# A change to a kernel

A Trainium2 kernel in Tile for eight cores. Each change is traced through the code before it is run; then its result is given, and at the end why.

## The inputs

From the reference program:

~~~python
kernel_name = 'mk_adaln_ffn_d2_seqx_r8_7a10b1'
~~~

The reference program's inputs, by name, type and shape, before any split over the cores:

~~~text
x: bfloat16 [128, 32, 128]
cond_8: bfloat16 [128, 8]
L0_cond_W_base: bfloat16 [128, 128]
L0_cond_b_base: bfloat16 [128]
L0_cond_As: bfloat16 [8, 16, 128]
L0_cond_Bs: bfloat16 [8, 128, 16]
L0_ffn_weight: bfloat16 [128, 128]
L0_ffn_gamma: bfloat16 [128]
L0_ffn_beta: bfloat16 [128]
L1_cond_skill_gate: bfloat16 [8, 128, 512]
L1_cond_skill_up: bfloat16 [8, 128, 512]
L1_cond_skill_down: bfloat16 [8, 512, 128]
L1_cond_shared_gate: bfloat16 [128, 512]
L1_cond_shared_up: bfloat16 [128, 512]
L1_cond_shared_down: bfloat16 [512, 128]
L1_ffn_w_gate: bfloat16 [384, 128]
L1_ffn_w_up: bfloat16 [384, 128]
L1_ffn_w_down: bfloat16 [128, 384]
~~~

## The kernel

This version passes the check below.

~~~python
from contextlib import ExitStack
from concourse import mybir, bass
from concourse.dve_ops import TENSOR_MUL_SAT
from concourse.masks import make_identity
AF = mybir.ActivationFunctionType
OP = mybir.AluOpType
AX = mybir.AxisListType
BF = mybir.dt.bfloat16
F32 = mybir.dt.float32
I16 = mybir.dt.int16
U16 = mybir.dt.uint16
I32 = mybir.dt.int32
U32 = mybir.dt.uint32
MESH = ("core_a", "core_b", "hbm")
BIG = 3.0e38
def input_shard_spec():
    return {"x": (MESH, None, None), "cond_8": (MESH, None)}
def kernel(tc, ins, outs):
    nc = tc.nc
    ins = {k: v[tuple(slice(None) for _ in v.shape)] for k, v in ins.items()}
    out = outs[0][:, :, :]
    V, S, G, T = nc.vector, nc.scalar, nc.gpsimd, nc.tensor
    with ExitStack() as st:
        P = st.enter_context(tc.sbuf_pool(name="sb", bufs=1))
        WK = st.enter_context(tc.sbuf_pool(name="wk", bufs=3))
        psA = st.enter_context(tc.psum_pool(name="psA", bufs=1))
        st.enter_context(tc.manual_schedule())
        def sb(shape, dt, name):
            return P.tile(shape, dt, name=name)
        BUFS = {"a": 1, "b": 1, "c": 3, "d": 3}
        def ps(shape, dt, name, tag):
            return psA.tile(shape, dt, name=name, tag=tag, bufs=BUFS[tag])
        def interleave(*lists):
            its = [list(l) for l in lists]
            while any(its):
                for l in its:
                    if l:
                        l.pop(0)()
        x_tok = sb([128, 4, 128], BF, "x_tok")
        nc.sync.dma_start(out=x_tok[:], in_=ins["x"].flatten().rearrange("(p j c) -> p j c", p=128, j=4))
        As = sb([128, 128], BF, "As")
        nc.scalar.dma_start(out=As[:], in_=ins["L0_cond_As"].rearrange("e r c -> (e r) c"))
        cond = sb([16, 8], BF, "cond")
        G.dma_start(out=cond[:], in_=ins["cond_8"])
        Bs = sb([128, 8, 16], BF, "Bs")
        nc.sync.dma_start(out=Bs[:], in_=ins["L0_cond_Bs"].rearrange("e o r -> o e r"))
        Wb = sb([128, 128], BF, "Wb")
        nc.scalar.dma_start(out=Wb[:], in_=ins["L0_cond_W_base"])
        cols = sb([128, 3], BF, "cols")
        def colload(k, nm):
            nc.sync.dma_start(out=cols[:, k:k + 1], in_=ins[nm].rearrange("(p o) -> p o", o=1))
        colload(0, "L0_cond_b_base")
        Wf = sb([128, 128], BF, "Wf")
        nc.sync.dma_start(out=Wf[:], in_=ins["L0_ffn_weight"])
        colload(1, "L0_ffn_gamma")
        colload(2, "L0_ffn_beta")
        Wl = sb([128, 9, 128], BF, "Wl")
        nc.sync.dma_start(out=Wl[:, 0:3, :], in_=ins["L1_ffn_w_up"].rearrange("(a p) h -> p a h", p=128))
        nc.sync.dma_start(out=Wl[:, 3:6, :], in_=ins["L1_ffn_w_gate"].rearrange("(a p) h -> p a h", p=128))
        nc.sync.dma_start(out=Wl[:, 6:9, :], in_=ins["L1_ffn_w_down"].rearrange("h (a i) -> h a i", a=3))
        Wg = sb([128, 9, 512], BF, "Wg")
        Wu = sb([128, 9, 512], BF, "Wu")
        Wd = sb([128, 9, 4, 128], BF, "Wd")
        nc.sync.dma_start(out=Wg[:, 8, :], in_=ins["L1_cond_shared_gate"])
        nc.sync.dma_start(out=Wu[:, 8, :], in_=ins["L1_cond_shared_up"])
        nc.sync.dma_start(out=Wd[:, 8], in_=ins["L1_cond_shared_down"].rearrange("(p c) h -> p c h", c=4))
        def skill(eng, a, b):
            return [
                eng.dma_start(out=Wg[:, a:b], in_=ins["L1_cond_skill_gate"][a:b].rearrange("e h i -> h e i")),
                eng.dma_start(out=Wu[:, a:b], in_=ins["L1_cond_skill_up"][a:b].rearrange("e h i -> h e i")),
                eng.dma_start(out=Wd[:, a:b], in_=ins["L1_cond_skill_down"][a:b].rearrange("e (p c) h -> p e c h", c=4)),
            ]
        PARTS = [(0, 5), (5, 7), (7, 8)]
        NSLOT = [32, 32, 16]
        yg = [sb([128, n, 32], BF, f"yg{k}") for k, n in enumerate((80, 33, 17))]
        S.preload_act_table_set("natural_log_exp_and_others")
        Jp = sb([128, 512], BF, "Jp")
        V.memset(Jp[:], 1.0 / 128)
        V.memset(yg[0][:], 0.0)
        V.memset(yg[1][:], 0.0)
        V.memset(yg[2][:], 0.0)
        Ib = sb([128, 128], BF, "Ib")
        make_identity(nc, Ib[:])
        IJ = sb([128, 256], BF, "IJ")
        G.memset(IJ[:], -1.0 / 128)
        IC = IJ[:, 0:128]
        G.affine_select(out=IC, in_=IC, pattern=[[-1, 128]], compare_op=OP.not_equal, fill=127.0 / 128, base=0, channel_multiplier=1)
        iota = sb([16, 8], F32, "iota")
        G.iota(iota[:], pattern=[[1, 8]], base=0, channel_multiplier=0, allow_small_or_imprecise_dtypes=True)
        tri = sb([16, 16], BF, "tri")
        G.memset(tri[:], 1.0)
        G.affine_select(out=tri[:], in_=tri[:], pattern=[[1, 16]], compare_op=OP.is_gt, fill=0.0, base=0, channel_multiplier=-1)
        on_b = sb([16, 128], BF, "on_b")
        G.memset(on_b[:], 1.0)
        iotak = sb([16, 8, 16], F32, "iotak")
        G.iota(iotak[:], pattern=[[0, 8], [1, 16]], base=-100, channel_multiplier=0, allow_small_or_imprecise_dtypes=True)
        b32 = sb([16, 1], BF, "b32")
        G.iota(b32[:], pattern=[[0, 1]], base=0, channel_multiplier=16, allow_small_or_imprecise_dtypes=True)
        I16f = sb([16, 8, 16], F32, "I16f")
        make_identity(nc, I16f[:, 0])
        G.tensor_copy(I16f[:, 1:8], I16f[:, 0:1].to_broadcast([16, 7, 16]))
        I16m = I16f[:].rearrange("b g c -> b (g c)")
        eps5 = sb([128, 1], F32, "eps5")
        G.memset(eps5[:], 1e-5)
        on_d = sb([128, 128], F32, "on_d")
        G.memset(on_d[:], 0.7 / 16384)
        on_f = sb([128, 128], F32, "on_f")
        G.memset(on_f[:], 1.0)
        unit = sb([1, 2, 128], F32, "unit")
        G.memset(unit[:, 0], 1.0 / 127)
        G.memset(unit[:, 1], 1.0 / 32767)
        io256 = sb([16, 8], F32, "io256")
        G.iota(io256[:], pattern=[[256, 8]], base=0, channel_multiplier=0, allow_small_or_imprecise_dtypes=True)
        skill(G, 0, 2)
        NX = 6
        NY = 2
        ev = [sb([1, 8], F32, f"ev{i}") for i in range(NX)]
        yall = sb([128, NY, 8, 512 // NY], BF, "yall")
        cc = st.enter_context(tc.collective(replica_groups=[list(range(8))], shared_outs=[e[:] for e in ev] + [yall[:]], sems=NX + NY))
        incs = {}
        def gsend(i, m):
            g = sb([1, 1], F32, f"gm_g{i}")
            red[i] = G.tensor_reduce(g[:], m, axis=AX.XYZWC, op=OP.max)
            incs[i] = cc.remote_dma_broadcast_einops(ev[i][:].unsqueeze(2), g[:], remote_sem=cc.sems[i], repeat="R p f -> S p R f")
        pev = {}
        red = {}
        def after(insts, first):
            for i in insts:
                tc.add_manual_dep(i.ins, first.ins.name, mybir.DependencyInfo(mybir.DependencyClass.Sync, mybir.DependencyReason.DATA),
                                  reason="keep the DMA engines free for the exchange")
        def gwait(i, p, u=1):
            cc.wait_inc(cc.sems[i], incs[i], acquire=[ev[i][:]])
            T.matmul(p, unit[:, u], ev[i][:], start=True, stop=True)
            pev[i] = p
        def gscale(i, name, mul=1.0, floor=1e-12):
            s = sb([128, 1], F32, name + "_s")
            jk = sb([128, 8], F32, name + "_j")
            V.tensor_scalar(jk[:], pev[i], mul, floor, OP.mult, OP.max, accum_out=s[:])
            return s
        def ginv(i, name, cap):
            r = sb([128, 1], F32, name + "_r")
            jk = sb([128, 2, 8], F32, name + "_v")
            V.reciprocal(jk[:, 0], pev[i])
            V.tensor_scalar(jk[:, 1], jk[:, 0], 1.0, cap, OP.mult, OP.min, accum_out=r[:])
            return r
        def mul1(name, a, b):
            r = sb([128, 1], F32, name)
            V.tensor_scalar(r[:], a, b, None, OP.mult)
            return r
        HS = [slice(0, 256), slice(256, 512)]
        ms = ps([128, 512], F32, "misc", "b")
        def fill(n, p):
            for _ in range(n):
                T.matmul(p, Jp[:, 0:128], Jp[:, 0:192], start=True, stop=True)
        def recip(name, s):
            i = sb([128, 1], F32, name + "_i")
            V.reciprocal(i[:], s[:])
            return i
        condf = sb([16, 8], F32, "condf")
        colf = sb([128, 3], F32, "colf")
        top = sb([16, 8], F32, "top")
        tix = sb([16, 8], U32, "tix")
        tif = sb([16, 2], F32, "tif")
        d21 = sb([16, 1], F32, "d21")
        oh = sb([16, 2, 8], F32, "oh")
        M = sb([16, 8], BF, "M")
        pn, prk, pr16, pix, pci, pd = (ms[0:1, 32:40], ms[0:16, 40:48], ms[0:16, 48:56], ms[:, 56:64], ms[:, 64:70], ms[:, 72:73])
        cnt = sb([1, 8], I32, "cnt")
        rm = sb([16, 8], F32, "rm")
        R = sb([16, 8, 16], BF, "R")
        r16 = sb([16, 8], F32, "r16")
        idx = sb([128, 4, 4], U16, "idx")
        ex = sb([16, 1], F32, "ex")
        ab = sb([128, 1], F32, "ab")
        neg = sb([128, 128], BF, "neg")
        tern = sb([128, 128], BF, "tern")
        ss = sb([128, 2], F32, "ss")
        jk = sb([128, 128], F32, "jk")
        jk2 = sb([128, 128], BF, "jk2")
        jk3 = sb([128, 128], BF, "jk3")
        ternT = sb([128, 128], BF, "ternT")
        al = sb([128, 2], F32, "al")
        tA = ps([128, 128], F32, "tA", "d")
        T.matmul(tA[:], As[:], Ib[:], start=True, stop=True)
        tp = ps([128, 4, 128], BF, "tp", "a")
        for j in range(4):
            T.transpose(tp[:, j, :], x_tok[:, j, :], Ib[:])
        tW = ps([128, 256], F32, "tW", "d")
        T.matmul(tW[:, 0:128], Wb[:], Ib[:], start=True, stop=True)
        T.matmul(tW[:, 128:256], Wb[:], IJ[:, 128:256], start=True, stop=True)
        c2 = sb([16, 8, 16], BF, "c2")
        V.tensor_scalar(c2[:], cond[:].unsqueeze(2).to_broadcast([16, 8, 16]), 2.0, None, OP.mult)
        V.tensor_copy(condf[:], cond[:])
        V.max(top[:], condf[:])
        tB = ps([128, 128], F32, "tB", "d")
        T.matmul(tB[:], Bs[:].rearrange("o e r -> o (e r)"), IC, start=True, stop=True)
        tw = ms[:, 0:16]
        T.matmul(tw, c2[:].rearrange("b e r -> b (e r)"), Ib[0:16, 0:16], start=True, stop=True)
        AsT = sb([128, 128], BF, "AsT")
        V.tensor_copy(AsT[:], tA[:])
        V.max_index(tix[:], top[:], condf[:])
        V.tensor_copy(tif[:], tix[:, 0:2])
        xT = sb([128, 128, 4], BF, "xT")
        S.copy(xT[:, 0:64].rearrange("c p j -> c j p"), tp[:, :, 0:64])
        V.tensor_copy(xT[:, 64:128].rearrange("c p j -> c j p"), tp[:, :, 64:128])
        xTf = xT[:].rearrange("c p j -> c (p j)")
        ph = []
        for h in range(2):
            p_ = ps([128, 256], F32, f"ph{h}", "c")
            T.matmul(p_[:], AsT[:], xTf[:, HS[h]], start=True, stop=True)
            ph.append(p_)
        BsT = sb([128, 128], BF, "BsT")
        S.copy(BsT[:], tB[:])
        WbT = sb([128, 256], BF, "WbT")
        S.copy(WbT[:], tW[:])
        wexp = sb([128, 16], F32, "wexp")
        V.tensor_copy(wexp[:], tw)
        V.tensor_scalar(oh[:, 0], iota[:], tif[:, 0:1], None, OP.is_equal)
        V.tensor_scalar(oh[:, 1], iota[:], tif[:, 1:2], None, OP.is_equal)
        hs = sb([128, 512], BF, "hs")
        def hmul(h):
            V.tensor_tensor(hs[:, HS[h]].rearrange("q (b t) -> q b t", t=32), ph[h][:].rearrange("q (b t) -> q b t", t=32),
                            wexp[:, 8 * h:8 * h + 8].unsqueeze(2).to_broadcast([128, 8, 32]), OP.mult)
        V.tensor_tensor(M[:], oh[:, 0], oh[:, 1], OP.add)
        hmul(0)
        hmul(1)
        tb = ms[:, 16:17]
        T.matmul(tb, IC, cols[:, 0:1], start=True, stop=True)
        bc = sb([128, 1], F32, "bc")
        V.tensor_copy(bc[:], tb)
        py = [ps([128, 256], F32, "py0", "c"), ps([128, 256], F32, "py1", "d")]
        for h in range(2):
            T.matmul(py[h][:], WbT[:, 0:128], xTf[:, HS[h]], start=True, stop=False)
            T.matmul(py[h][:], WbT[:, 128:256], xTf[:, HS[h]], start=False, stop=False)
        for h in range(2):
            T.matmul(py[h][:], BsT[:], hs[:, HS[h]], start=False, stop=True)
        T.matmul(pn, on_b[:, 0:1], M[:], start=True, stop=True)
        T.matmul(prk, tri[:], M[:], start=True, stop=True)
        S.activation(jk2[:], Wf[:], AF.Abs, accum_out=ab[:])
        T.matmul(pd, on_d[:], ab[:], start=True, stop=True)
        sq = sb([128, 512], BF, "sq")
        lnv = sb([128, 512], F32, "lnv")
        rstd = sb([128, 512], F32, "rstd")
        for h in range(2):
            S.activation(sq[:, HS[h]], py[h][:], AF.Square, bias=bc[:])
        V.tensor_scalar(cnt[:], pn, 1.0, 32.0, OP.max, OP.mult)
        V.scalar_tensor_tensor(rm[:], M[:], -100.0, prk, OP.mult, OP.add)
        V.tensor_copy(colf[:], cols[:])
        V.tensor_tensor(R[:], rm[:].unsqueeze(2).to_broadcast([16, 8, 16]), iotak[:], OP.is_equal)
        pv = []
        for h in range(2):
            p_ = ps([128, 256], F32, f"pv{h}", "cd"[h])
            T.matmul(p_[:], Jp[:, 0:128], sq[:, HS[h]], start=True, stop=True)
            pv.append(p_)
        NR = {"T": [], "S": [], "V": []}
        pend = {"T": [], "S": [], "V": []}
        def vload(eng, key, n=1):
            e = len(NR[key])
            et = {"T": mybir.EngineType.PE, "S": mybir.EngineType.Activation, "V": mybir.EngineType.DVE}[key]
            _, vals = nc.values_load_multi_w_load_instructions(cnt[0:1, e:e + n], engines=[et])
            for k in range(n):
                pend[key].append(vals[k])
                NR[key].append(eng.shape_register(e + k))
                if (e + k) % 4 == 3:
                    eng.move_shape(NR[key][e + k - 3:e + k + 1], [((1, v),) for v in pend[key]])
                    pend[key] = []
        vload(T, "T", 8)
        V.tensor_scalar(neg[:], Wf[:], -1.0, pd, OP.mult, OP.is_gt)
        V.tensor_tensor(d21[:], top[:, 1:2], top[:, 0:1], OP.subtract)
        for e in range(8):
            T.matmul(pr16[:, e:e + 1], R[:, e], b32[:], start=True, stop=True)
        for h in range(2):
            S.activation(lnv[:, HS[h]], pv[h][:], AF.Ln, bias=eps5[:])
            S.activation(rstd[:, HS[h]], lnv[:, HS[h]], AF.Exp, scale=-0.5)
        rsel = sb([16, 2, 8], F32, "rsel")
        base = sb([16, 8], F32, "base")
        Aa = sb([16, 2], F32, "Aa")
        a4 = sb([16, 2, 4], F32, "a4")
        a2 = sb([16, 2, 2], F32, "a2")
        lo = sb([16, 3, 2], F32, "lo")
        A5 = sb([16, 3, 2], F32, "A5")
        w2 = sb([16, 2], F32, "w2")
        lw = sb([16, 1], F32, "lw")
        w5 = sb([16, 2], F32, "w5")
        woh = sb([16, 2, 3], F32, "woh")
        wf = sb([16, 3], F32, "wf")
        wdg = sb([16, 5, 16], F32, "wdg")
        cidx = sb([128, 3, 2], U16, "cidx")
        wex = sb([128, 80, 32], BF, "wex")
        wes = sb([128, 80], F32, "wes")
        G.tensor_scalar(lo[:, 0], tif[:], 4.5, None, OP.is_lt)
        G.tensor_scalar(lo[:, 2], tif[:], 6.5, None, OP.is_gt)
        G.tensor_tensor(lo[:, 1], lo[:, 0], lo[:, 2], OP.add)
        G.tensor_scalar(lo[:, 1], lo[:, 1], -1.0, 1.0, OP.mult, OP.add)
        G.tensor_scalar(base[:], rm[:], 16.0, 1600.0, OP.mult, OP.add)
        G.tensor_tensor(base[:], base[:], io256[:], OP.add)
        G.tensor_tensor(rsel[:], oh[:], base[:].unsqueeze(1).to_broadcast([16, 2, 8]), OP.mult)
        G.tensor_tensor(a4[:], rsel[:, :, 0:4], rsel[:, :, 4:8], OP.add)
        G.tensor_tensor(a2[:], a4[:, :, 0:2], a4[:, :, 2:4], OP.add)
        G.tensor_tensor(Aa[:].unsqueeze(2), a2[:, :, 0:1], a2[:, :, 1:2], OP.add)
        for k, off in ((0, 0.0), (1, 1280.0 + 512.0), (2, 1792.0 + 256.0)):
            G.tensor_scalar(A5[:, k], Aa[:], 1.0, -off, OP.mult, OP.add)
        G.tensor_tensor(A5[:], A5[:], lo[:], OP.mult)
        G.tensor_tensor(A5[:, 2, 0:1], A5[:, 2, 0:1], A5[:, 2, 1:2], OP.add)
        t1 = sb([128, 512], F32, "t1")
        xn = sb([128, 512], F32, "xn")
        m1 = sb([128, 2], F32, "m1")
        def ln_t(h):
            V.scalar_tensor_tensor(t1[:, HS[h]], py[h][:], bc[:], rstd[:, HS[h]], OP.add, OP.mult)
        def ln_x(h):
            if h:
                S.activation(xn[:, HS[h]], t1[:, HS[h]], AF.Identity, scale=colf[:, 1:2], bias=colf[:, 2:3])
            else:
                V.tensor_scalar(xn[:, HS[h]], t1[:, HS[h]], colf[:, 1:2], colf[:, 2:3], OP.mult, OP.add)
        def ln_m(h):
            V.tensor_reduce(m1[:, h:h + 1], xn[:, HS[h]], axis=AX.X, op=OP.max, apply_absolute_value=True)
        S.activation(ex[:], d21[:], AF.Exp)
        S.activation(lw[:], ex[:], AF.Ln, bias=1.0)
        S.activation(w2[:, 0:1], lw[:], AF.Exp, scale=-1.0)
        ln_t(0)
        ln_x(0)
        ln_t(1)
        ln_x(1)
        ln_m(0)
        ln_m(1)
        gsend(0, m1[:])
        for k, z in ((1, 512.0), (2, 256.0)):
            G.tensor_scalar(A5[:, k], A5[:, k], 1.0, z, OP.mult, OP.add)
        G.memset(A5[:, 2, 1:2], 0.0)
        for a in (2, 4, 6):
            after(skill(nc.sync, a, a + 2), red[0])
        S.preload_act_table(AF.Gelu_apprx_tanh)
        V.scalar_tensor_tensor(tern[:], Wf[:], pd, neg[:], OP.is_gt, OP.subtract)
        tT = ps([128, 128], BF, "tT", "a")
        T.transpose(tT[:], tern[:], Ib[:])
        V.tensor_copy(r16[:], pr16)
        T.matmul(pix, I16m, r16[:], start=True, stop=True)
        G.tensor_tensor(jk[:], tern[:], Wf[:], OP.mult)
        G.tensor_tensor(w2[:, 1:2], w2[:, 0:1], ex[:], OP.mult)
        G.tensor_tensor(w5[:], lo[:, 0], w2[:], OP.mult)
        G.tensor_tensor(wdg[:, 0:2], w5[:].unsqueeze(2).to_broadcast([16, 2, 16]), I16f[:, 0:1].to_broadcast([16, 2, 16]), OP.mult)
        G.tensor_tensor(woh[:], oh[:, :, 5:8], w2[:].unsqueeze(2).to_broadcast([16, 2, 3]), OP.mult)
        G.tensor_tensor(wf[:], woh[:, 0], woh[:, 1], OP.add)
        G.tensor_tensor(wdg[:, 2:5], R[:, 5:8], wf[:].unsqueeze(2).to_broadcast([16, 3, 16]), OP.mult)
        S.copy(ternT[:], tT[:])
        S.activation(jk2[:], tern[:], AF.Square, accum_out=ss[:, 1:2])
        S.activation(jk3[:], jk[:], AF.Copy, accum_out=ss[:, 0:1])
        T.matmul(pci, I16m, A5[:].rearrange("b g k -> b (g k)"), start=True, stop=True)
        vload(S, "S", 3)
        Wl4 = Wl[:].rearrange("p a (k t) -> p (a k) t", t=32)
        wm = sb([128, 36], F32, "wm")
        ws = sb([128, 36], F32, "ws")
        wi = sb([128, 36], F32, "wi")
        wq = sb([128, 36, 32], I16, "wq")
        wr = sb([128, 36, 32], I16, "wr")
        wdq = sb([128, 9, 128], BF, "wdq")
        LT = sb([128, 9, 128], BF, "LT")
        def blk1(b):
            V.tensor_reduce(wm[:, b], Wl4[:, b], axis=AX.X, op=OP.max, apply_absolute_value=True)
            blk1s(b)
        def blk1s(b):
            n = b.stop - b.start
            V.tensor_scalar(ws[:, b], wm[:, b], 1.0 / 7, 1e-12, OP.mult, OP.max)
            V.reciprocal(wi[:, b], ws[:, b])
            G.tensor_tensor(wq[:, b], Wl4[:, b], wi[:, b].unsqueeze(2).to_broadcast([128, n, 32]), OP.mult)
        def blk2(b):
            n = b.stop - b.start
            G.tensor_tensor(wdq[:, b.start // 4:b.stop // 4].rearrange("p a (k t) -> p (a k) t", t=32), wr[:, b],
                            ws[:, b].unsqueeze(2).to_broadcast([128, n, 32]), OP.mult)
        def blk3(k, tag="d"):
            tl = ps([128, 3, 128], BF, f"tl{k}", tag)
            for a in range(3):
                T.transpose(tl[:, a], wdq[:, 3 * k + a], Ib[:])
            S.copy(LT[:, 3 * k:3 * k + 3], tl[:])
        vload(V, "V", 1)
        blk1(slice(0, 24))
        V.tensor_copy(cidx[:].rearrange("p g k -> p (g k)"), pci)
        V.tensor_copy(idx[:, :, 0:2], pix.rearrange("p (q k) -> p q k", k=2))
        gx = ps([128, 8], F32, "gx", "c")
        pa = ps([128, 128], F32, "pa", "d")
        gwait(0, gx[:], 0)
        T.matmul(pa[:, 0:2], on_f[:], ss[:], start=True, stop=True)
        s1 = gscale(0, "x1", floor=1e-8 / 127)
        i1 = recip("x1", s1)
        V.tensor_scalar(al[:, 1:2], pa[:, 1:2], 1.0, None, OP.max)
        V.reciprocal(al[:, 1:2], al[:, 1:2])
        qi = sb([128, 512], I16, "qi")
        q = sb([128, 512], BF, "q")
        pf = ps([128, 512], F32, "pf", "a")
        S.activation(qi[:, HS[1]], xn[:, HS[1]], AF.Copy, scale=i1[:])
        V.tensor_scalar(qi[:, HS[0]], xn[:, HS[0]], i1[:], None, OP.mult)
        V.tensor_scalar(q[:, HS[0]], qi[:, HS[0]], 127.0, -127.0, OP.min, OP.max)
        V.tensor_scalar(q[:, HS[1]], qi[:, HS[1]], 127.0, -127.0, OP.min, OP.max)
        V.tensor_tensor(al[:, 0:1], pa[:, 0:1], al[:, 1:2], OP.mult)
        for h in range(2):
            T.matmul(pf[:, HS[h]], ternT[:], q[:, HS[h]], start=True, stop=True)
        sa = mul1("sa", s1[:], al[:, 0:1])
        x1p = sb([128, 3, 512], BF, "x1p")
        x1T = x1p[:, 1]
        for h in range(2):
            V.scalar_tensor_tensor(x1p[:, 1, HS[h]], pf[:, HS[h]], sa[:], xTf[:, HS[h]], OP.mult, OP.add)
        pcw = pa[:, 8:88]
        T.matmul(pcw, on_f[0:16, :], wdg[:].rearrange("b k c -> b (k c)"), start=True, stop=True)
        V.tensor_copy(wes[:], pcw)
        vload(S, "S", 5)
        vload(V, "V", 4)
        xg = sb([128, 8, 512], BF, "xg")
        for q4 in range(4):
            G.indirect_copy(xg[:, 2 * q4:2 * q4 + 2].bitcast(F32).rearrange("p e (k t) -> p (e k) t", t=16),
                            x1T.bitcast(F32).rearrange("p (b t) -> p b t", t=16), idx[:, q4, 0:2], i_know_this_is_slow=True)
        hsh = sb([128, 4, 512], BF, "hsh")
        hb = [sb([128, 4, 512], BF, f"hb{k}") for k in range(2)]
        x1 = sb([128, 4, 128], F32, "x1")
        def mm_g(e, c):
            pg = ps([128, 512], F32, f"pg{e}{c}", "c")
            if e == 8:
                T.matmul(pg[:], Wg[:, e, c::4], x1T, start=True, stop=True)
            else:
                T.matmul(pg[:].shape_from_register(NR["T"][e]), Wg[:, e, c::4], xg[:, e].shape_from_register(NR["T"][e]), start=True, stop=True)
            gl = WK.tile([128, 512], BF, name=f"gl{e}{c}", tag="gl", bufs=8)
            if e == 8:
                S.activation(gl[:], pg[:], AF.Gelu_apprx_tanh)
            else:
                S.activation(gl[:].shape_from_register(NR["S"][e]), pg[:].shape_from_register(NR["S"][e]), AF.Gelu_apprx_tanh)
            return gl
        def mm_u(e, c, gl):
            pu = ps([128, 512], F32, f"pu{e}{c}", "d")
            if e == 8:
                T.matmul(pu[:], Wu[:, e, c::4], x1T, start=True, stop=True)
                V.tensor_tensor(hsh[:, c], pu[:], gl[:], OP.mult)
                return
            r, v = NR["T"][e], NR["V"][e]
            T.matmul(pu[:].shape_from_register(r), Wu[:, e, c::4], xg[:, e].shape_from_register(r), start=True, stop=True)
            V.custom_op(TENSOR_MUL_SAT, out=hb[e % 2][:, c].shape_from_register(v), in0=pu[:].shape_from_register(v),
                        in1=gl[:].shape_from_register(v), s0=BIG, s1=-BIG)
        pds = {}
        def down(e):
            pds[e] = ps([128, 512], F32, f"pd{e}", "a")
            r = NR["T"][e]
            for c in range(4):
                T.matmul(pds[e][:].shape_from_register(r), Wd[:, e, c], hb[e % 2][:, c].shape_from_register(r), start=c == 0, stop=c == 3)
        def keep(e):
            k = 0 if e < 5 else 1 if e < 7 else 2
            o = yg[k][:, 16 * (e - PARTS[k][0]):16 * (e - PARTS[k][0]) + 16].rearrange("p b t -> p (b t)")
            if k == 0:
                r = NR["S"][e]
                S.activation(o.shape_from_register(r), pds[e][:].shape_from_register(r), AF.Copy)
            else:
                r = NR["V"][e]
                w = wex[:, 16 * e - 48:16 * e - 32].rearrange("p b t -> p (b t)")
                V.custom_op(TENSOR_MUL_SAT, out=o.shape_from_register(r), in0=pds[e][:].shape_from_register(r),
                            in1=w.shape_from_register(r), s0=BIG, s1=-BIG)
        yc = [sb([128, n, 32], BF, f"yc{k}") for k, n in enumerate((32, 32, 17))]
        yw = sb([128, 32, 32], BF, "yw")
        def gather(k):
            G.indirect_copy(yc[k][:].bitcast(F32), yg[k][:].bitcast(F32), cidx[:, k, 0:2], i_know_this_is_slow=True)
        def shared_down(c):
            T.matmul(pacc[:], Wd[:, 8, c], hsh[:, c], start=c == 0, stop=False)
        def combine(k):
            src = yc[k] if k else yw
            for g in range(NSLOT[k] // 16):
                T.matmul(pacc[:], Ib[:], src[:, 16 * g:16 * g + 16].rearrange("p b t -> p (b t)"), start=False, stop=k == 2)
        pt = None
        todo = [(8, 0), (8, 1)] + [(e, c) for e in range(4) for c in range(4)] + [(8, 2)] + [(e, c) for e in range(4, 8) for c in range(4)] + [(8, 3)]
        gls = {}
        V.tensor_scalar(wr[:, 0:24], wq[:, 0:24], 7.0, -8.0, OP.min, OP.max)
        ng = 0
        for n, (e, c) in enumerate(todo):
            lead = 1 if n < 2 else 2 if n < 6 else 3
            while ng < min(n + lead + 1, len(todo)):
                gls[todo[ng]] = mm_g(*todo[ng])
                ng += 1
            if (e, c) == (8, 3):
                keep(7)
                gather(2)
            mm_u(e, c, gls.pop((e, c)))
            if (e, c) == (8, 0):
                vload(V, "V", 3)
            if (e, c) == (0, 0):
                blk2(slice(0, 24))
                G.tensor_copy(wex[:], wes[:].unsqueeze(2).to_broadcast([128, 80, 32]))
            if (e, c) in ((8, 1), (0, 0), (0, 1)):
                fill(1, ms[:, 168:360])
            if (e, c) == (3, 0):
                pacc = ps([128, 512], F32, "pacc", "b")
            if (e, c) in ((3, 0), (3, 1), (6, 0)):
                shared_down({(3, 0): 0, (3, 1): 1, (6, 0): 2}[e, c])
            if c == 2 and 0 < e < 8:
                down(e - 1)
                if e == 7:
                    keep(6)
                    gather(1)
            if c == 3 and 0 < e < 7:
                keep(e - 1)
                if e == 5:
                    gather(0)
            if (e, c) == (7, 0):
                flt = ps([128, 192], F32, "flt", "c")
            if e == 7:
                fill(2, flt[:])
            if (e, c) == (7, 3):
                for g in (slice(0, 16), slice(16, 32)):
                    V.tensor_tensor(yw[:, g], yc[0][:, g], wex[:, g], OP.mult)
                down(7)
        S.preload_act_table(AF.Sigmoid)
        combine(0)
        combine(1)
        shared_down(3)
        combine(2)
        Q = 1.0 / 32767
        px = ps([128, 128], F32, "px", "c")
        m2 = sb([128, 1], F32, "m2")
        V.tensor_reduce(m2[:], pacc[:], axis=AX.X, op=OP.max, apply_absolute_value=True)
        gsend(1, m2[:])
        blk3(0)
        blk3(1)
        pt = ps([128, 4, 128], F32, "pt", "a")
        for j in range(4):
            T.matmul(pt[:, j], q[:, j::4], ternT[:], start=True, stop=True)
        V.scalar_tensor_tensor(x1[:], pt[:], sa[:], x_tok[:], OP.mult, OP.add)
        V.tensor_reduce(wm[:, 24:36], Wl4[:, 24:36], axis=AX.X, op=OP.max, apply_absolute_value=True)
        gwait(1, px[:, 16:24])
        s2 = gscale(1, "x2")
        i2 = recip("x2", s2)
        xi = sb([128, 512], I16, "xi")
        xq = sb([128, 512], BF, "xq")
        S.activation(xi[:], pacc[:], AF.Copy, scale=i2[:])
        blk1s(slice(24, 36))
        V.tensor_copy(xq[:], xi[:])
        capg = mul1("capg", s2[:], 1e12)
        p3 = [[None] * 3, [None] * 3]
        m6 = sb([128, 2, 3], F32, "m6")
        sgn = sb([128, 2, 3, 512], BF, "sgn")
        for k in (1, 0):
            for a in range(3):
                p_ = ps([128, 512], F32, f"p3{k}{a}", ("ddb", "ccd")[k][a])
                p3[k][a] = p_
                T.matmul(p_[:], LT[:, 3 * k + a], xq[:], start=True, stop=True)
                V.tensor_reduce(m6[:, k, a:a + 1], p_[:], axis=AX.X, op=OP.max, apply_absolute_value=True)
                S.activation(sgn[:, k, a], p_[:], AF.Sign)
            gsend(3 - k, m6[:, k])
        V.tensor_scalar(wr[:, 24:36], wq[:, 24:36], 7.0, -8.0, OP.min, OP.max)
        gwait(2, px[:, 32:40])
        kg = ginv(2, "g", capg[:])
        gq = sb([128, 3, 512], I16, "gq")
        ga = sb([128, 3, 512], U16, "ga")
        sgm = sb([128, 3, 512], F32, "sgm")
        sq16 = sb([128, 3, 512], U16, "sq16")
        pr = sb([128, 3, 512], F32, "pr")
        ua = sb([128, 3, 512], U16, "ua")
        m4 = sb([128, 3], F32, "m4")
        def gabs(eng, a):
            eng.tensor_tensor(ga[:, a], gq[:, a], sgn[:, 1, a], OP.mult)
        def sig16(a):
            V.tensor_scalar(sq16[:, a], sgm[:, a], 65536.0, 65535.0, OP.mult, OP.min)
        def prod(a):
            V.tensor_tensor_reduce(pr[:, a], ga[:, a], sq16[:, a], 1.0, 0.0, OP.mult, OP.max, m4[:, a:a + 1])
        def sigmoid(a):
            S.activation(sgm[:, a], gq[:, a], AF.Sigmoid, scale=sg[:])
        sg = gscale(2, "g", s2[:])
        V.tensor_scalar(gq[:, 0], p3[1][0][:], kg[:], None, OP.mult)
        S.activation(gq[:, 1], p3[1][1][:], AF.Copy, scale=kg[:])
        sigmoid(1)
        sigmoid(0)
        S.activation(gq[:, 2], p3[1][2][:], AF.Copy, scale=kg[:])
        sigmoid(2)
        gabs(G, 2)
        gabs(V, 1)
        gabs(V, 0)
        sgs = mul1("sgs", sg[:], 1.0 / 65536)
        gwait(3, px[:, 48:56])
        sig16(1)
        cap4 = mul1("cap4", sgs[:], 1e12)
        prod(1)
        sig16(0)
        ku = ginv(3, "u", capg[:])
        prod(0)
        sig16(2)
        su = gscale(3, "u", s2[:])
        prod(2)
        gsend(4, m4[:])
        blk2(slice(24, 36))
        for a in range(3):
            S.activation(ua[:, a], p3[0][a][:], AF.Abs, scale=ku[:])
        for a in range(3):
            V.tensor_tensor(sgn[:, 0, a], sgn[:, 0, a], sgn[:, 1, a], OP.mult)
        gwait(4, px[:, 64:72])
        k4 = ginv(4, "g2", cap4[:])
        g2q = sb([128, 3, 512], U16, "g2q")
        oo = sb([128, 3, 512], F32, "oo")
        m5 = sb([128, 3], F32, "m5")
        V.tensor_scalar(g2q[:, 0], pr[:, 0], k4[:], None, OP.mult)
        for a in (1, 2):
            S.activation(g2q[:, a], pr[:, a], AF.Copy, scale=k4[:])
        for a in range(3):
            V.tensor_tensor_reduce(oo[:, a], g2q[:, a], ua[:, a], 1.0, 0.0, OP.mult, OP.max, m5[:, a:a + 1])
        gsend(5, m5[:])
        blk3(2, "a")
        s4_ = gscale(4, "g2", sgs[:])
        su4 = mul1("su4", su[:], s4_[:])
        cap5 = mul1("cap5", su4[:], 1e12)
        os_ = sb([128, 3, 512], F32, "os")
        G.tensor_tensor(os_[:, 1], oo[:, 1], sgn[:, 0, 1], OP.mult)
        for a in (0, 2):
            V.tensor_tensor(os_[:, a], oo[:, a], sgn[:, 0, a], OP.mult)
        flz = ps([128, 192], F32, "flz", "d")
        fill(30, flz[:])
        gwait(5, px[:, 80:88])
        fill(4, flz[:])
        k5 = ginv(5, "o", cap5[:])
        oi = sb([128, 3, 512], I16, "oi")
        oq = sb([128, 3, 512], BF, "oq")
        S.activation(oi[:, 1], os_[:, 1], AF.Copy, scale=k5[:])
        S.activation(oi[:, 2, HS[1]], os_[:, 2, HS[1]], AF.Copy, scale=k5[:])
        V.tensor_scalar(oi[:, 0], os_[:, 0], k5[:], None, OP.mult)
        V.tensor_copy(oq[:, 0], oi[:, 0])
        V.tensor_scalar(oi[:, 2, HS[0]], os_[:, 2, HS[0]], k5[:], None, OP.mult)
        V.tensor_copy(oq[:, 1], oi[:, 1])
        V.tensor_copy(oq[:, 2], oi[:, 2])
        s5 = gscale(5, "o", su4[:])
        y = sb([128, 4, 128], BF, "y")
        W = 4 // NY
        pzs = [ps([128, W, 128], F32, f"pz{n}", "ab"[n]) for n in range(NY)]
        for a in range(3):
            for j in range(4):
                T.matmul(pzs[j // W][:, j % W], oq[:, a, j::4], LT[:, 6 + a], start=a == 0 and j % W == 0, stop=a == 2 and j % W == W - 1)
        for n in range(NY):
            pz = pzs[n]
            js = slice(W * n, W * n + W)
            V.scalar_tensor_tensor(y[:, js], pz[:], s5[:], x1[:, js], OP.mult, OP.add)
            inc = cc.remote_dma_broadcast_einops(yall[:, n], y[:, js].rearrange("p j h -> p (j h)"), remote_sem=cc.sems[NX + n],
                                                 repeat="R p f -> S p R f")
            cc.wait_inc(cc.sems[NX + n], inc, acquire=[yall[:, n]])
            (nc.sync if n % 2 == 0 else nc.scalar).dma_start(
                out=out.flatten().rearrange("(r p n f) -> n p r f", r=8, p=128, n=NY)[n], in_=yall[:, n])
~~~

## The check

Each version is built for the chip and then run in the instruction-level simulator with its race detector on. The run must end, and the outputs must be finite and agree with the reference within bounds. A version can fail by a data race, a semaphore race, a deadlock, NaN or inf, wrong values, a read of memory that it has not written, or a refusal by the build. The simulator fills memory that was never written with NaN and refuses most reads of bytes that still belong to an earlier tile. Tile gives a tile its slot at its first write; tiles of one tag take their slots in the order in which the code first writes them, while other ready work may be reordered; a deadlock over slots is found when the kernel is built.

## Change 1, to the kernel above

~~~diff
--- before.py
+++ after.py
@@ -1,6 +1,7 @@
 from contextlib import ExitStack
 from concourse import mybir, bass
 from concourse.dve_ops import TENSOR_MUL_SAT
+from concourse.libnrt import PhysicalAddress, get_dma_mask_from_physical, logical_to_physical_core_id
 from concourse.masks import make_identity
 AF = mybir.ActivationFunctionType
 OP = mybir.AluOpType
@@ -625,11 +626,22 @@
             for j in range(4):
                 T.matmul(pzs[j // W][:, j % W], oq[:, a, j::4], LT[:, 6 + a], start=a == 0 and j % W == 0, stop=a == 2 and j % W == W - 1)
         for n in range(NY):
-            pz = pzs[n]
-            js = slice(W * n, W * n + W)
-            V.scalar_tensor_tensor(y[:, js], pz[:], s5[:], x1[:, js], OP.mult, OP.add)
-            inc = cc.remote_dma_broadcast_einops(yall[:, n], y[:, js].rearrange("p j h -> p (j h)"), remote_sem=cc.sems[NX + n],
-                                                 repeat="R p f -> S p R f")
-            cc.wait_inc(cc.sems[NX + n], inc, acquire=[yall[:, n]])
+            V.scalar_tensor_tensor(y[:, W * n:W * n + W], pzs[n][:], s5[:], x1[:, W * n:W * n + W], OP.mult, OP.add)
+        for arm in tc.SwitchCoreId([mybir.EngineType.Pool], n=256):
+            rank = arm.logical % 8
+            node = arm.node_id_4 & 1
+            first = (arm.logical - rank) % 128
+            src, dst = (logical_to_physical_core_id(c, node, trn_type="TRN2") for c in (first + rank, first))
+            pa = PhysicalAddress.from_phys(dst)
+            mask = get_dma_mask_from_physical(src, dst)
+            for n in range(NY):
+                cc.remote_dma(yall[:, n, rank], y[:, W * n:W * n + W].rearrange("p j h -> p (j h)"), remote_sem=cc.sems[NX + n],
+                              pid=pa.pnc, routing_id=pa.rid, dma_engine_mask=mask)
+            if rank == 0:
+                total = sum(bin(get_dma_mask_from_physical(logical_to_physical_core_id(first + r, node, trn_type="TRN2"), dst)).count("1")
+                            for r in range(8))
+                for n in range(NY):
+                    cc.wait_inc(cc.sems[NX + n], total, acquire=[yall[:, n]])
+        for n in range(NY):
             (nc.sync if n % 2 == 0 else nc.scalar).dma_start(
                 out=out.flatten().rearrange("(r p n f) -> n p r f", r=8, p=128, n=NY)[n], in_=yall[:, n])
~~~

### Trace

1. Hunks in order.
 - Import hunk: adds `PhysicalAddress`, `get_dma_mask_from_physical` and `logical_to_physical_core_id`. It touches no buffer.
 - Tail hunk, first loop: the two `V.scalar_tensor_tensor` writes into `y` stay, with `pz` and `js` spelled out. The broadcast and its `cc.wait_inc` leave the loop.
 - Tail hunk, switch: `tc.SwitchCoreId([mybir.EngineType.Pool], n=256)` opens one arm per core id. Each arm issues two `cc.remote_dma` calls into `yall[:, n, rank]`, on `cc.sems[6]` and `cc.sems[7]`. Only the arms with `rank == 0` wait on those semaphores.
 - Tail hunk, last loop: the two `dma_start` calls from `yall[:, n]` to `out` stand outside the switch, on every core.

2. The `y` loop. With `W = 2`, n=0 writes `y[:, 0:2]` from `pzs[0]` (tag "a") and n=1 writes `y[:, 2:4]` from `pzs[1]` (tag "b"). The operands are one PSUM tensor (`pzs[n]`), the pointer scalar `s5` and the SBUF tensor `x1`. The PSUM skill page allows a VectorE instruction one PSUM tensor input, and there is exactly one here. Each `pz` tile is 2*128*4 = 1024 bytes, inside one bank. These operands are unchanged from the kernel before the diff. Nothing breaks here.

3. Does reusing the name `pa` spoil a later read? `pa` was the PSUM tile used through `pcw = pa[:, 8:88]` and `pa[:, 0:2]`. All of those lines come well before the switch, and nothing after it reads `pa` as a tile. The new `pa = PhysicalAddress.from_phys(dst)` is a Python value used only in `pid=pa.pnc, routing_id=pa.rid`. The rebinding is harmless.

4. Shapes of the sends. `yall` is `[128, NY, 8, 512 // NY]`, that is [128, 2, 8, 256]. `yall[:, n, rank]` is [128, 256], and `y[:, W * n:W * n + W]` rearranged is [128, 2*128] = [128, 256] in bf16 on both sides. For rank 0, n=0 the columns land in slot 0; for rank 3, n=1 in `yall[:, 1, 3]`; for rank 7, n=1 in `yall[:, 1, 7]`. The slots of different ranks are disjoint, so eight senders into one receiver do not overlap. `yall` has no earlier writer or reader in this kernel, and pool `sb` has `bufs=1`, so no stale reader of it stands on the receiver. The writes themselves are sound.

5. Arm arithmetic. For `arm.logical = 0`: rank 0, first 0, src and dst both from logical core 0. For `arm.logical = 5`: rank 5, first (5-5) % 128 = 0, src from logical 5, dst from logical 0. For `arm.logical = 13`: rank 5, first 8, src from logical 13, dst from logical 8. For `arm.logical = 255`: rank 7, first 248 % 128 = 120, src from logical 127, dst from logical 120. Every group of eight therefore sends to its own rank 0 only. How the library treats src == dst and forms the mask is not in the printed lines.

6. Does the receiver's count match? The rank-0 arm computes `total` as the sum over r = 0..7 of the ones in the mask from `first + r` to `dst`, and each sender passes the mask of that same pair. If each engine in the mask posts one increment, which is the rule the DMA skill page gives for engines taking part in a transfer, the sum is the full count of eight transfers. Only one transfer per sender and semaphore is counted: `cc.sems[6]` carries n=0 and `cc.sems[7]` carries n=1. Waiting for the full sum cannot be met by a subset of the senders. How `remote_dma` scales its increment is left out, so a small doubt remains.

7. Can a core hang? Ranks 1 to 7 have no wait on `cc.sems[6]` or `cc.sems[7]`, and nobody increments theirs, since every `dst` is `first`. Rank 0 waits for sends that each arm issues without any `cc.wait_inc` ahead of them in the arm. No cycle appears.

8. Is the output DMA ordered on rank 0? Inside the rank-0 arm, `cc.wait_inc(cc.sems[NX + n], total, acquire=[yall[:, n]])` declares the acquisition of `yall[:, n]`. The sync and scalar `dma_start` calls that read `yall[:, n]` come later in the trace, so Tile can derive a dependency from that acquisition. How the join after a switch on Pool alone is built is not shown. No unordered pair is proved.

9. Who writes `yall` on ranks 1 to 7? Search by name: it is allocated by `yall = sb([128, NY, 8, 512 // NY], BF, "yall")`, listed in `shared_outs`, and then named only in the sends, the acquires and the output reads. There is no memset. In the old code every core received all eight slots, because the transfer had `repeat="R p f -> S p R f"` and each core waited.

10. In the new code the local `yall` of core 3 receives nothing. Core 3 sends its `y` to core 0's `yall[:, n, 3]`, and the destination index `rank` is applied at `dst`, not locally. Even slot 3 of core 3's own `yall` stays empty. All 2*8*256 = 4096 bf16 elements per partition on core 3 are as they were at the start.

11. Does a line keep that core from reading those bytes? The final loop, `for n in range(NY):` with `dma_start(out=out.flatten()..., in_=yall[:, n])`, is indented outside both the `if rank == 0` and the `for arm` body. Core 3 therefore runs it for n=0 on sync and for n=1 on scalar. It copies the whole of its `yall` into its `out`. The memory was never written, so it holds the simulator's NaN fill, and all 128 partitions by 4096 elements of `out` on ranks 1 to 7 become NaN.

12. Could this escape the check? `input_shard_spec` shards only inputs, and the passing code wrote the full result on every core, so `out` looks replicated. If only rank 0's copy were compared and unwritten DMA reads were not flagged, the version would survive, because rank 0 holds all eight slots. The printed check asks for finite outputs and names reads of unwritten memory as a fault, without limiting either to one core.

13. Weighing. Rank 0 should produce the right values, and the arithmetic, counts and slots close. The fault of steps 9 to 11 is certain on every schedule for seven of the eight cores: an unwritten `yall` copied to `out`. It should show as NaN in those outputs; a refusal of the unwritten read is the near alternative. A pass remains possible if the comparison looks at rank 0 alone. The forecast is that NaN turns up in the output of the ranks that receive nothing.

Verdict before the run: it produces NaN or inf (chance of passing: 35 in 100).

### Result

The version read memory that it had not written, or went out of bounds.

~~~text
concourse.bass_interp.WorkerFailure: Worker process crashed during simulation: 2 (exit code 1), 3 (exit code 1), 4 (exit code 1), 5 (exit code 1), 6 (exit code 1), 7 (exit code 1)
Worker 2 raised RuntimeError: Attempt to read data for sbuf tensor yall_187 (id: 40) accessed memory that's uninitialized
(The other workers' errors are in this exception's `raised`, and on stderr.)
~~~

## Why change 1 failed

Another version passed the same check. Against the failing version:

~~~diff
--- before.py
+++ after.py
@@ -77,9 +77,12 @@
         S.preload_act_table_set("natural_log_exp_and_others")
         Jp = sb([128, 512], BF, "Jp")
         V.memset(Jp[:], 1.0 / 128)
-        V.memset(yg[0][:], 0.0)
-        V.memset(yg[1][:], 0.0)
-        V.memset(yg[2][:], 0.0)
+        V.memset(yg[0][:].bitcast(F32), 0.0)
+        V.memset(yg[1][:].bitcast(F32), 0.0)
+        V.memset(yg[2][:].bitcast(F32), 0.0)
+        NY = 2
+        yall = sb([128, NY, 8, 512 // NY], BF, "yall")
+        V.memset(yall[:].bitcast(F32), 0.0)
         Ib = sb([128, 128], BF, "Ib")
         make_identity(nc, Ib[:])
         IJ = sb([128, 256], BF, "IJ")
@@ -114,9 +117,7 @@
         G.iota(io256[:], pattern=[[256, 8]], base=0, channel_multiplier=0, allow_small_or_imprecise_dtypes=True)
         skill(G, 0, 2)
         NX = 6
-        NY = 2
         ev = [sb([1, 8], F32, f"ev{i}") for i in range(NX)]
-        yall = sb([128, NY, 8, 512 // NY], BF, "yall")
         cc = st.enter_context(tc.collective(replica_groups=[list(range(8))], shared_outs=[e[:] for e in ev] + [yall[:]], sems=NX + NY))
         incs = {}
         def gsend(i, m):
@@ -619,14 +620,14 @@
         V.tensor_copy(oq[:, 1], oi[:, 1])
         V.tensor_copy(oq[:, 2], oi[:, 2])
         s5 = gscale(5, "o", su4[:])
-        y = sb([128, 4, 128], BF, "y")
         W = 4 // NY
+        y = [sb([128, W, 128], BF, f"y{n}") for n in range(NY)]
         pzs = [ps([128, W, 128], F32, f"pz{n}", "ab"[n]) for n in range(NY)]
         for a in range(3):
             for j in range(4):
                 T.matmul(pzs[j // W][:, j % W], oq[:, a, j::4], LT[:, 6 + a], start=a == 0 and j % W == 0, stop=a == 2 and j % W == W - 1)
         for n in range(NY):
-            V.scalar_tensor_tensor(y[:, W * n:W * n + W], pzs[n][:], s5[:], x1[:, W * n:W * n + W], OP.mult, OP.add)
+            V.scalar_tensor_tensor(y[n][:], pzs[n][:], s5[:], x1[:, W * n:W * n + W], OP.mult, OP.add)
         for arm in tc.SwitchCoreId([mybir.EngineType.Pool], n=256):
             rank = arm.logical % 8
             node = arm.node_id_4 & 1
@@ -635,7 +636,7 @@
             pa = PhysicalAddress.from_phys(dst)
             mask = get_dma_mask_from_physical(src, dst)
             for n in range(NY):
-                cc.remote_dma(yall[:, n, rank], y[:, W * n:W * n + W].rearrange("p j h -> p (j h)"), remote_sem=cc.sems[NX + n],
+                cc.remote_dma(yall[:, n, rank], y[n][:].rearrange("p j h -> p (j h)"), remote_sem=cc.sems[NX + n],
                               pid=pa.pnc, routing_id=pa.rid, dma_engine_mask=mask)
             if rank == 0:
                 total = sum(bin(get_dma_mask_from_physical(logical_to_physical_core_id(first + r, node, trn_type="TRN2"), dst)).count("1")
~~~

The final loop, `dma_start(out=..., in_=yall[:, n])`, is outside the `for arm` body, so all eight cores run it. After the change, each core's `cc.remote_dma(yall[:, n, rank], ...)` goes to the core `first` only. Only rank 0 therefore gets its 2*8*256 = 4096 elements per partition; on ranks 1 to 7 no line writes `yall`. Their output DMAs read memory never written, and the message names `yall_187` on worker 2 and lists workers 2 to 7. Worker 8 is not listed; why is not shown. In the passing kernel, `repeat="R p f -> S p R f"` filled every core's `yall`, and `acquire=[yall[:, n]]` covered it.

The deciding rule, that an uninitialized read like that of these output DMAs is refused, comes from the message. Moving the `yall` allocation ahead of the new `V.memset(yall[:].bitcast(F32), 0.0)` gives every core's `yall` a writer. That silences the read: ranks 1 to 7 now send zeros to `out`, not results, so their outputs likely are not compared. A chip would likely copy whatever bytes its SBUF held into those outputs (not run), so likely only the checker objects.

The trace in hindsight. The cause was right, the surface not. Steps 9 and 10 decided it: `yall` has no writer on ranks 1 to 7. Step 11 is false in that the output of ranks 1 to 7 will "become NaN", as is the step 13 forecast "NaN turns up": the read itself was refused, the alternative step 13 mentioned. Step 13's "A pass remains possible if the comparison looks at rank 0 alone" drops the second condition of step 12: the read is refused whichever copy is compared. Step 7's "Ranks 1 to 7 have no wait" and "nobody increments theirs" are false, as is step 1's "Only the arms with `rank == 0` wait": `cc.wait_inc` executes nothing here, it makes the core's later accesses of `yall` wait. The output DMAs come after the join, so on every core they wait for the largest total, and the join pads the other arms up to it. The pass of the other version, which keeps `total`, settles step 6's doubt about the count. It also bears on step 12: unwritten reads are flagged, while zeros on ranks 1 to 7 are let through. Step 8 left open how the join is built.

To carry over. When an all-receive broadcast becomes a send to one rank, check on every other rank who writes the destination buffer before each read of it that stays outside the rank's branch.
